# Two gated-expert attention layers with embedding, layer norms and token pooling

A Trainium2 kernel in raw Bass, and a series of changes to it. Each change is traced through the code, then its result is given.

The kernel runs two attention phases over 16 items of 512 tokens, the first with 4 score blocks per head group and the second with 16. `Phase.tokens(n)` lists the work of step n as tokens (kind, item, index), and every engine walks the same list and runs the kinds for which it has a handler. Embedding rows for the first phase are gathered into one buffer, `emb_t`, while in the second phase `W["q"]`, `W["k"]`, `W["v"]` and `W["o"]` are rebuilt per item from expert mixes. Three shared PSUM banks, T, A and B, pass results from TensorE to VectorE and ScalarE. Semaphores order everything: `ready` and `free` count uses of each bank through `ph.use`, `chain` counts linked VectorE steps through `ph.chained`, and the `d_` semaphores count DMAs.

## The inputs

The reference program's inputs, by name, type and shape:

~~~text
x: int32 [16, 512]
L0_tok_emb: float32 [8000, 256]
L0_attn_key: float32 [512, 2, 256]
L0_attn_value: float32 [512, 2, 256]
L0_attn_mag_q: float32 []
L0_attn_dir_q: float32 [256, 256]
L0_attn_A_q: float32 [8, 256]
L0_attn_B_q: float32 [256, 8]
L0_attn_bias_q: float32 [256]
L0_attn_mag_v: float32 []
L0_attn_dir_v: float32 [256, 256]
L0_attn_A_v: float32 [8, 256]
L0_attn_B_v: float32 [256, 8]
L0_attn_bias_v: float32 [256]
L0_attn_k_w: float32 [256, 256]
L0_attn_k_b: float32 [256]
L0_attn_out_w: float32 [256, 256]
L0_attn_out_b: float32 [256]
L0_ffn_gw1: float32 [64, 256]
L0_ffn_gb1: float32 [64]
L0_ffn_gw2: float32 [8, 64]
L0_ffn_gb2: float32 [8]
L0_ffn_qWm: float32 [256, 256]
L0_ffn_qU: float32 [8, 256, 16]
L0_ffn_qS: float32 [8, 16]
L0_ffn_qV: float32 [8, 16, 256]
L0_ffn_qb: float32 [256]
L0_ffn_kWm: float32 [256, 256]
L0_ffn_kU: float32 [8, 256, 16]
L0_ffn_kS: float32 [8, 16]
L0_ffn_kV: float32 [8, 16, 256]
L0_ffn_kb: float32 [256]
L0_ffn_vWm: float32 [256, 256]
L0_ffn_vU: float32 [8, 256, 16]
L0_ffn_vS: float32 [8, 16]
L0_ffn_vV: float32 [8, 16, 256]
L0_ffn_vb: float32 [256]
L0_ffn_oWm: float32 [256, 256]
L0_ffn_oU: float32 [8, 256, 16]
L0_ffn_oS: float32 [8, 16]
L0_ffn_oV: float32 [8, 16, 256]
L0_ffn_ob: float32 [256]
~~~

## The kernel

This version passes the check below. Parts that the changes do not touch are left out, as marked.

~~~python
from contextlib import ExitStack
import numpy as np
import concourse.bass as bass
from concourse import mybir
F32, BF16, I32, U32 = mybir.dt.float32, mybir.dt.bfloat16, mybir.dt.int32, mybir.dt.uint32
ALU, ACT, AX = mybir.AluOpType, mybir.ActivationFunctionType, mybir.AxisListType
P = 128
BATCH, SEQ, D = 16, 512, 256
HEADS, HD = 16, 16
EXPERTS, RANK, GATE_H = 8, 16, 64
DORA_R = 8
TOK = 512
NT = TOK // P
ITEMS = BATCH * SEQ // TOK
KC = D // P
GROUPS, GH = 4, 4
SPLIT = 96
MASK0, MAX0, KALL = 96, 104, 106
SCALE = HD ** -0.5
EPS = 1e-5
FAR = 2.0 ** 40
PARTS = dict(q=(0, 0, 0, 1, 1, 2), k=(2, 0, 1, 0, 1, 0))
ROOT_STEPS = 12
NPROB = 8
def have(m):
    return 0 <= m < ITEMS
def weave(a, b):
    keyed = [((i + 0.5) / len(x), j, i, tok) for j, x in enumerate((a, b)) for i, tok in enumerate(x)]
    return [tok for _, _, _, tok in sorted(keyed, key=lambda e: e[:3])]
class Phase:
    def __init__(self, second):
        self.second = second
        self.blocks = 16 if second else 4
        self.steps = self.blocks // 4
        self.bank_of = dict(x="T", m="T", q0="A", k0="B", ct1="A", o0="B", o1="A", wo="B", q1="A", k1="B",
                            ct0="B", v0="A", v1="B", t0="A", t1="B", wq="A", wk="B", wv="A", pl="B")
        self.chain = dict(ms=1, x=1) if second else dict(ms=1, x=1, pns=2, lns=2, nm=1)
        self.use, self.chained = {}, {}
        count = {"T": 0, "A": 0, "B": 0}
        links = 0
        for n in range(-1, ITEMS + 1):
            for tok in self.tokens(n):
                kind, m, x = tok
                if kind in self.bank_of:
                    count[self.bank_of[kind]] += 1
                    self.use[kind, m, x] = count[self.bank_of[kind]]
                if kind == "M" and x[1] == self.blocks - 1:
                    self.chained["ms", m, x[0]] = links
                    links += self.chain["ms"]
                elif kind in self.chain:
                    self.chained[kind, m, x] = links
                    links += self.chain[kind]
    def roots(self, n):
        return [] if self.second else [("nm", n, i) for i in range(ROOT_STEPS)]
    def first_work(self, n, g):
        items, late, roots = [], [], self.roots(n)
        if g == 0:
            if have(n + 1) and n >= 1:
                items.append(("sw", n + 1, 0))
            items.append(("vc", n, 3))
            if n >= 1:
                items += [("ct1", n - 1, 0), ("o0", n - 1, 0), ("o1", n - 1, 0), ("lns", n - 1, 0)]
                late.append(("st", n - 1, 0))
            if have(n + 2):
                late.append(("pa", n + 2, 0))
        if g == 1:
            if have(n + 1):
                items += [("q1", n + 1, 0), ("k1", n + 1, 0), ("qm", n + 1, 1), ("km", n + 1, 1)]
            items = weave(items, ([("pns", n + 2, 0)] if have(n + 2) else []) + roots[:3])
        if g == 2:
            if have(n + 1):
                items += [("sw", n + 1, 1), ("v0", n + 1, 0), ("v1", n + 1, 0)]
            items = weave(items, roots[3:]) + ([("pna", n + 2, 0)] if have(n + 2) else [])
            late += [("rs", n, 0)] + ([("ps", n + 2, 0)] if have(n + 2) else [])
            if have(n + 3):
                late.append(("prep", n + 3, 0))
            late.append(("rb", n, 0))
        if g == 3:
            items.append(("ct0", n, 0))
            if n >= 1:
                items.append(("lna", n - 1, 0))
            if have(n + 2):
                items += [("t0", n + 2, 0), ("t1", n + 2, 0)]
            if n >= 1:
                items.append(("pl", n - 1, 0))
                late.append(("s2", n - 1, 0))
            if have(n + 2):
                items += [(x, n + 2, 0) for x in ("q0", "k0", "qm", "km")]
            if have(n + 1):
                late += [("vc", n + 1, i) for i in range(3)]
            if have(n + 3):
                late.append(("pg", n + 3, 0))
        return items, late
    def second_work(self, n, g):
        items, late = [], []
        if g == 0:
            items.append(("vc", n, 3))
            if have(n + 1):
                items += [(x, n + 1, 0) for x in ("q0", "k0", "qm", "km")]
                late.append(("sw", n + 1, 0))
            if have(n + 2):
                items.insert(0, ("prep", n + 2, 0))
        if g == 1:
            if n >= 1:
                items += [("ct1", n - 1, 0), ("o0", n - 1, 0), ("o1", n - 1, 0)]
                late.append(("st", n - 1, 0))
            items.append(("wo", n, 0))
        if g == 2:
            items.append(("rs", n, 0))
            if have(n + 1):
                items += [("q1", n + 1, 0), ("k1", n + 1, 0), ("qm", n + 1, 1), ("km", n + 1, 1)]
                late.append(("sw", n + 1, 1))
            late.append(("rb", n, 0))
        if g == 3:
            items.append(("ct0", n, 0))
            if have(n + 1):
                items += [("v0", n + 1, 0), ("v1", n + 1, 0)]
                late += [("vc", n + 1, i) for i in range(3)]
            if have(n + 2):
                items += [(x, n + 2, 0) for x in ("t0", "t1", "wq", "wk", "wv")]
        return items, late
    def tokens(self, n):
        if n == -1:
            prepare = lambda m: ([(x, m, 0) for x in ("prep", "pg", "pa", "ps", "pns")] + self.roots(m - 2)
                                 + [(x, m, 0) for x in ("pna", "t0", "t1")]
                                 + [(x, m, 0) for x in ("wq", "wk", "wv") if self.second])
            half = lambda m, c: [(f"q{c}", m, 0), (f"k{c}", m, 0), ("qm", m, c), ("km", m, c), ("sw", m, c)]
            out = prepare(0) + half(0, 0) + half(0, 1) + [("sr", 0, 0), ("sr", 0, 1), ("v0", 0, 0), ("v1", 0, 0)]
            out += [("vc", 0, 0), ("vc", 0, 1), ("vc", 0, 2), ("sr", 0, 2)] + prepare(1)
            if not self.second:
                out += half(1, 0) + [("prep", 2, 0), ("pg", 2, 0)]
            out += [("M", 0, (g, k)) for g in range(2) for k in range(self.blocks)]
            return out + [("m", 0, 0), ("md", 0, 0)]
        if n == ITEMS:
            out = [("pv", n - 1, (3, self.steps - 1)), ("x", n - 1, 3), ("ct1", n - 1, 0), ("o0", n - 1, 0), ("o1", n - 1, 0)]
            if not self.second:
                out += [("lns", n - 1, 0)] + self.roots(n) + [("lna", n - 1, 0), ("pl", n - 1, 0)]
            return out + [("st", n - 1, 0), ("s2", n - 1, 0)]
        out = []
        for g in range(GROUPS):
            ahead = lambda d: (n + (g + d) // 4, (g + d) % 4)
            before = (n, g - 1) if g else (n - 1, 3)
            started = [tok for tok in [("sr", *ahead(3)), ("md", *ahead(1))] if have(tok[1])]
            more, late = self.second_work(n, g) if self.second else self.first_work(n, g)
            turned = [("x", *before)] if have(before[0]) else []
            items = started + more[:1] + turned + more[1:]
            done = 0
            for k in range(self.blocks):
                out.append(("s", n, (g, k)))
                if k % 4 == 1:
                    step = g * self.steps + k // 4 - 1
                    if step >= 0:
                        out.append(("pv", n, (step // self.steps, step % self.steps)))
                    elif n > 0:
                        out.append(("pv", n - 1, (3, self.steps - 1)))
                if have(ahead(2)[0]):
                    out.append(("M", ahead(2)[0], (ahead(2)[1], k)))
                if k == 0 and have(ahead(1)[0]):
                    out.append(("m", *ahead(1)))
                if k >= 1:
                    upto = (k * len(items)) // (self.blocks - 1)
                    out += items[done:upto]
                    done = upto
            out += late
        return out
    def run(self, engine, handlers):
        def emit(template, reg):
            for kind, m, x in self.tokens(template):
                if kind not in handlers:
                    continue
                if reg is None:
                    value = lambda f, m=m: f(m)
                    item = m
                else:
                    def value(f, m=m):
                        a, b = f(m), f(m + 1)
                        assert a > 0 and f(m + ITEMS - 6) == a + (b - a) * (ITEMS - 6), kind
                        return reg * (b - a) + (a - 2 * (b - a)) if b != a else a
                    item = reg + (m - 2) if m != 2 else reg
# ... lines 180 to 190 left out
def tower(nc, ctx, io, out):
    sb = lambda name, shape, dt: ctx.enter_context(nc.sbuf_tensor(name, shape, dt))
    ps = lambda name: ctx.enter_context(nc.psum_tensor(name, [P, 512], F32))
    sem = lambda name: ctx.enter_context(nc.semaphore(name))
    dram = lambda name, shape, dt: nc.dram_tensor(name, shape, dt, kind="Internal").ap()
# ... lines 196 to 216 left out
    W = {a: sb(f"w_{a}", [P, KC, D], F32) for a in "qkvo"}
# ... lines 218 to 240 left out
    coef_b = {a: sb(f"coef_{a}", [P, 1], F32) for a in "qkvo"}
    sc = [ps("sc0"), ps("sc1")]
    mx = [ps("mx0"), ps("mx1")]
    ctxp = ps("ctxp")
    bank = {"T": ps("bankT"), "A": ps("bankA"), "B": ps("bankB")}
    def rsqrt_steps(eng, dst, var, tmp, y):
        magic = tmp.bitcast(I32)
        steps = [lambda: eng.tensor_scalar(magic, var.bitcast(I32), 1, None, ALU.logical_shift_right),
                 lambda: eng.tensor_scalar(y.bitcast(I32), magic, -1.0, float(0x5F3759DF), ALU.mult, ALU.add)]
        for i in range(3):
            to = dst if i == 2 else y
            steps += [lambda: eng.tensor_tensor(tmp, y, y, ALU.mult),
                      lambda: eng.scalar_tensor_tensor(out=tmp, in0=tmp, scalar=-0.5, in1=var, op0=ALU.mult, op1=ALU.mult),
                      lambda to=to: eng.scalar_tensor_tensor(out=to, in0=tmp, scalar=1.5, in1=y, op0=ALU.add, op1=ALU.mult)]
        return steps
    s_late = sem("su_late_loads")
    def setup():
# ... lines 258 to 268 left out
        with nc.Block() as block:
# ... lines 270 to 301 left out
            def _(pool):
                nc.gpsimd.memset(kstack[MASK0:P], 1.0).then_inc(s_fill, 1)
# ... lines 304 to 306 left out
                def link(ins):
                    links[0] += 1
                    ins.then_inc(s_chain, 1)
                    dve.wait_ge(s_chain, links[0])
# ... lines 311 to 337 left out
            def _(pe):
                pe.wait_ge(s_w, setup.loads)
                for i, a in enumerate("qv"):
                    for c in range(KC):
                        last = nc.tensor.matmul(sc[i][:, c * D:(c + 1) * D], A_t[a][:, c * P:(c + 1) * P], Bt_t[a][:],
                                                start=True, stop=True)
                last.then_inc(s_pe, 1)
                pe.wait_ge(s_set, 2)
                nc.tensor.matmul(mx[0][:, 0:2], ones[:], ssum[:], start=True, stop=True).then_inc(s_pe, 1)
    def attention(second):
        ph = Phase(second)
        NB = ph.blocks
# ... lines 350 to 366 left out
        def hold(eng, semaphore, count):
            eng.wait_ge(semaphore, count)
            if not isinstance(count, int):
                eng.sem_inc(s["waits_done"])
        def before_use(eng, value, kind, x=0):
            first = value(lambda m: ph.use[kind, m, x] - 1)
            if not (isinstance(first, int) and first == 0):
                eng.wait_ge(free[ph.bank_of[kind]], value(lambda m: ph.use[kind, m, x] - 1))
        def wait_bank(eng, value, kind, x=0):
            eng.wait_ge(ready[ph.bank_of[kind]], value(use(kind, x)))
        with nc.Block() as block:
            @block.tensor
            def _(pe):
                mm = nc.tensor.matmul
                def read_out(value, kind, *operands):
                    for x in operands:
                        if ph.bank_of[x] != ph.bank_of[kind]:
                            pe.wait_ge(free[ph.bank_of[x]], value(use(x)))
                def score(m, value, g, k):
# ... lines 386 to 399 left out
                    last.then_inc(s["score_ready"], 1)
                def maximum(m, value, g, k):
                    t, j = divmod(k, 4)
                    if k == 0:
# ... lines 404 to 415 left out
                def values(m, value, g, step):
# ... lines 417 to 432 left out
                    last.then_inc(s["pv_done"], 1)
                def max_rows(m, value, g):
                    before_use(pe, value, "m", g)
                    pe.wait_ge(s["max_split"], value(lambda m: slot(m, g) + 1))
                    rows = bank["T"][0:2 * GH, :].bitcast(BF16)
                    for i in range(NT):
                        last = nc.tensor.transpose(rows[:, i * P:(i + 1) * P], mh[:, i, :, :].rearrange("p a j -> p (a j)"), identb[:])
                    last.then_inc(ready["T"], 1)
                def turn_context(m, value, g):
                    before_use(pe, value, "x", g)
                    pe.wait_ge(s["ctx_copied"], value(lambda m: slot(m, g) + 1))
                    for i in range(NT):
                        last = nc.tensor.transpose(bank["T"][:, i * P:(i + 1) * P], ctxS[:, i * P:(i + 1) * P], ident[:])
                    last.then_inc(ready["T"], 1)
                def turn_normal(c):
                    def f(m, value, _):
                        before_use(pe, value, f"ct{c}")
                        pe.wait_ge(free["T"], value(use("x", 2 * c + 1)))
                        to = bank[ph.bank_of[f"ct{c}"]]
                        for i in range(NT):
                            last = nc.tensor.transpose(to[:, i * P:(i + 1) * P], ctxn[:, i, c * P:(c + 1) * P], ident[:])
                        last.then_inc(ready[ph.bank_of[f"ct{c}"]], 1)
                    return f
# ... lines 456 to 467 left out
                def project_t(a, c):
                    def f(m, value, _):
                        before_use(pe, value, f"{a}{c}")
                        if c == 0:
                            read_out(value, f"{a}{c}", "t0", "t1", *(["w" + a] if second else []))
                        to = bank[ph.bank_of[f"{a}{c}"]]
                        for kc in range(KC):
                            last = mm(to[:], W[a][:, kc, c * P:(c + 1) * P], hnT[:, kc, :], start=(kc == 0), stop=(kc == KC - 1))
                        last.then_inc(ready[ph.bank_of[f"{a}{c}"]], 1)
                    return f
                def project(kind, a, half, src):
                    def f(m, value, _):
                        before_use(pe, value, kind)
# ... lines 481 to 490 left out
                    return f
                def experts(a):
                    def f(m, value, _):
                        before_use(pe, value, "w" + a)
                        pe.wait_ge(s["uc_ready"], value(lambda m: uc_count(m, a)))
                        to = bank[ph.bank_of["w" + a]]
                        for c in range(KC):
                            last = mm(to[:, c * D:(c + 1) * D], vall[a][:, c * P:(c + 1) * P], uc[a][:], start=True, stop=True)
                        last.then_inc(ready[ph.bank_of["w" + a]], 1)
                    return f
                def pool_tokens(m, value, _):
                    before_use(pe, value, "pl")
                    pe.wait_ge(s["hnew_ready"], value(lambda m: m + 1))
                    to = bank[ph.bank_of["pl"]]
                    for c in range(KC):
                        for i in range(NT):
                            last = mm(to[:, c * BATCH:(c + 1) * BATCH], hnew[:, i, c * P:(c + 1) * P], mean_sel[:],
                                      start=(i == 0), stop=(i == NT - 1))
                    last.then_inc(ready[ph.bank_of["pl"]], 1)
                ph.run(pe, dict(s=score, M=maximum, pv=values, m=max_rows, x=turn_context, ct0=turn_normal(0), ct1=turn_normal(1),
                                t0=turn_tokens(0), t1=turn_tokens(1), q0=project_t("q", 0), k0=project_t("k", 0),
# ... lines 512 to 515 left out
            def _(act):
                def exponent(m, value, g, k):
                    block_no = lambda m: slot(m, g) * NB + k
                    at = (g * NB + k) % NPROB
                    act.wait_ge(s["score_ready"], value(lambda m: block_no(m) + 1))
                    if k % 4 == 0 and (not isinstance(m, int) or block_no(m) >= NPROB):
                        act.wait_ge(s["pv_done"], value(lambda m: block_no(m) // 4 - 1))
                    nc.scalar.activation(prob[:, at, :], sc[k % 2][:], ACT.Exp, scale=SCALE).then_inc(s["exp_done"], 1)
                def copy_context(m, value, g, step):
                    if step != ph.steps - 1:
                        return
                    act.wait_ge(s["pv_done"], value(lambda m: (slot(m, g) + 1) * ph.steps))
                    if not isinstance(m, int) or slot(m, g) > 0:
                        act.wait_ge(ready["T"], value(lambda m: ph.use["x", m, g - 1] if g else ph.use["x", m - 1, 3]))
                    nc.scalar.copy(ctxS[:], ctxp[:]).then_inc(s["ctx_copied"], 1)
                def high_part(a, c):
                    def f(m, value, _):
                        wait_bank(act, value, f"{a}{c}")
                        if not isinstance(m, int) or m > 0:
                            act.wait_ge(d_write[c], value(lambda m: 96 * m))
                        nc.scalar.activation(part[a, c, 0][:], bank[ph.bank_of[f"{a}{c}"]][:], ACT.Identity,
                                             bias=bias_col[fam, a][:, c:c + 1]).then_inc(s["qk_high"], 1)
                    return f
                def max_rows(m, value, g):
                    hold(act, free["T"], value(use("m", g)))
                    for a in range(2):
                        act.dma_start(qstack[MAX0 + a:MAX0 + a + 1, g], mrow[a * GH:(a + 1) * GH, :]).then_inc(d_max[g], 16)
                def middle_part(a):
                    def f(m, value, c):
                        act.wait_ge(free[ph.bank_of[f"{a}{c}"]], value(use(f"{a}{c}")))
                        nc.scalar.copy(part[a, c, 1][:], rest[a][:]).then_inc(s["qk_rest"], 1)
                    return f
                def copy_bank(kind, to):
                    def f(m, value, _):
                        wait_bank(act, value, kind)
                        if kind == "ct0" and (not isinstance(m, int) or m > 0):
                            act.wait_ge(ready[ph.bank_of["o1"]], value(lambda m: ph.use["o1", m - 1, 0]))
                        nc.scalar.copy(to, bank[ph.bank_of[kind]][:]).then_inc(free[ph.bank_of[kind]], 1)
                    return f
# ... lines 555 to 559 left out
            def _(dve):
                def linker(value, key):
                    done = [0]
                    def link(ins):
                        done[0] += 1
                        ins.then_inc(s["chain"], 1)
                        k = done[0]
                        hold(dve, s["chain"], value(lambda m: ph.chained[key[0], m, key[1]] + k))
                    return link, done
                def maximum(m, value, g, k):
                    t, j = divmod(k, 4)
                    block_no = lambda m: slot(m, g) * NB + k
                    if k == 0 and (not isinstance(m, int) or slot(m, g) > 0):
                        dve.wait_ge(s["max_split"], value(lambda m: slot(m, g)))
                    dve.wait_ge(s["max_ready"], value(lambda m: block_no(m) + 1))
                    if second:
                        ins = nc.vector.tensor_reduce(mf[:, t, j:j + 1], mx[k % 2][:], AX.X, ALU.max, negate=True)
                    else:
                        ins = nc.vector.tensor_reduce(mf[:, :, j], mx[k % 2][:].rearrange("p (i q) -> p i q", i=NT), AX.X, ALU.max, negate=True)
                    ins.then_inc(s["max_done"], 1)
                    if k == NB - 1:
                        link, done = linker(value, ("ms", g))
                        dve.wait_ge(s["max_done"], value(lambda m: block_no(m) + 1))
                        if not isinstance(m, int) or slot(m, g) > 0:
                            dve.wait_ge(ready["T"], value(lambda m: ph.use["m", m, g - 1] if g else ph.use["m", m - 1, 3]))
                        link(nc.vector.tensor_copy(mh[:, :, 0, :], mf[:]))
                        nc.vector.tensor_tensor(mh[:, :, 1, :], mf[:], mh[:, :, 0, :], ALU.subtract).then_inc(s["max_split"], 1)
                        assert done[0] == ph.chain["ms"]
                def max_rows(m, value, g):
                    wait_bank(dve, value, "m", g)
                    if not isinstance(m, int) or slot(m, g) > 0:
                        dve.wait_ge(d_max[(g - 1) % 4], value(lambda m: 32 * (m + 1 if g else m)))
                    nc.vector.tensor_copy(mrow[:], bank["T"][0:2 * GH, :].bitcast(BF16)[:, 0:TOK]).then_inc(free["T"], 1)
                def normalise(m, value, g):
                    link, done = linker(value, ("x", g))
                    wait_bank(dve, value, "x", g)
                    heads = bank["T"][:].rearrange("p (i j e) -> p i j e", i=NT, j=GH)
                    link(nc.vector.reciprocal(rden[:], heads[:, :, :, HD]))
                    if not isinstance(m, int) or m > 0:
                        dve.wait_ge(ready[ph.bank_of[f"ct{g // 2}"]], value(lambda m: ph.use[f"ct{g // 2}", m - 1, 0]))
                    to = ctxn[:, :, g * 64:(g + 1) * 64].rearrange("p i (j e) -> p i j e", j=GH)
# ... lines 601 to 603 left out
                    last.then_inc(free["T"], 1)
                def rest_part(a, c):
                    kind = f"{a}{c}"
                    def f(m, value, _):
                        dve.wait_ge(s["qk_high"], value(lambda m: 4 * m + piece[kind]))
                        if not isinstance(m, int) or c or m > 0:
                            dve.wait_ge(s["qk_parts"], value(lambda m: 4 * m + piece[kind] - 2))
                        nc.vector.scalar_tensor_tensor(out=rest[a][:], in0=bank[ph.bank_of[kind]][:], scalar=bias_col[fam, a][:, c:c + 1],
                                                       in1=part[a, c, 0][:], op0=ALU.add, op1=ALU.subtract).then_inc(free[ph.bank_of[kind]], 1)
                    return f
                def take_values(kind, half):
                    def f(m, value, _):
                        wait_bank(dve, value, kind)
                        if half == 0 and (not isinstance(m, int) or m > 0):
                            dve.wait_ge(s["v_copied"], value(lambda m: 4 * m))
                        nc.vector.tensor_tensor(vs[:, 2 * half:2 * half + 2, :], bank[ph.bank_of[kind]][:].rearrange("p (i o) -> p i o", i=2),
                                                bias_row[fam, "v"][:].unsqueeze(1).to_broadcast([P, 2, D]), ALU.add).then_inc(free[ph.bank_of[kind]], 1)
                    return f
                def add_residual(kind, half):
                    def f(m, value, _):
                        wait_bank(dve, value, kind)
                        if half == 0:
                            dve.wait_ge(s["res_ready"], value(lambda m: m + 1))
                            if not isinstance(m, int) or m > 0:
                                dve.wait_ge(d_out, value(lambda m: 16 * m))
                        nc.vector.tensor_tensor(hout[:, 2 * half:2 * half + 2, :], bank[ph.bank_of[kind]][:].rearrange("p (i o) -> p i o", i=2),
                                                res[:, 2 * half:2 * half + 2, :], ALU.add).then_inc(free[ph.bank_of[kind]], 1)
                    return f
                def experts(a):
                    kind = "w" + a
                    def f(m, value, _):
                        wait_bank(dve, value, kind)
                        nc.vector.tensor_tensor(W[a][:], bank[ph.bank_of[kind]][:].rearrange("p (c o) -> p c o", c=KC),
                                                main[a][:], ALU.add).then_inc(free[ph.bank_of[kind]], 1)
                    return f
                def statistics(kind, src, at):
                    def f(m, value, _):
                        link, done = linker(value, (kind + "s", 0))
                        if kind == "pn":
                            dve.wait_ge(s["pe_added"], value(lambda m: m + 1))
                        else:
                            dve.wait_ge(free[ph.bank_of["o1"]], value(use("o1")))
                            dve.wait_ge(free[ph.bank_of["o0"]], value(use("o0")))
                        for i in range(NT):
                            ins = nc.vector.bn_stats(stats[kind][:, i, :], src[:, i, :])
                        link(ins)
                        for i in range(NT):
                            ins = nc.vector.bn_aggr(aggr[:, at + i, :], stats[kind][:, i, :])
                        ins.then_inc(s["chain"], 1)
                    return f
                def inverse_root(n, value, i):
                    dve.wait_ge(s["chain"], value(lambda n: ph.chained["nm", n, i - 1] + 1 if i else ph.chained["nm", n, 0]))
                    var = root[:, 3, :]
                    steps = [lambda: nc.vector.tensor_scalar(var, aggr[:, :, 1], EPS, None, ALU.add)]
                    steps += rsqrt_steps(nc.vector, root[:, 0, :], var, root[:, 1, :], root[:, 2, :])
                    assert len(steps) == ROOT_STEPS
                    steps[i]().then_inc(s["chain"], 1)
                def normalise_rows(kind, src, dst, at, done_sem):
                    def f(m, value, _):
                        back = 2 if kind == "pn" else -1
                        dve.wait_ge(s["chain"], value(lambda m: ph.chained["nm", m - back, ROOT_STEPS - 1] + 1))
                        if kind == "pn":
                            if not isinstance(m, int) or m > 0:
                                dve.wait_ge(ready[ph.bank_of["t1"]], value(lambda m: ph.use["t1", m - 1, 0]))
                        elif not isinstance(m, int) or m > 0:
                            dve.wait_ge(d_out2, value(lambda m: 16 * m))
                            dve.wait_ge(ready[ph.bank_of["pl"]], value(lambda m: ph.use["pl", m - 1, 0]))
                        for i in range(NT):
                            ins = nc.vector.tensor_scalar(dst[:, i, :], src[:, i, :], aggr[:, at + i, 0:1], root[:, 0, at + i:at + i + 1],
                                                          ALU.subtract, ALU.mult)
                        ins.then_inc(done_sem, 1)
                    return f
                def pool_tokens(m, value, _):
                    wait_bank(dve, value, "pl")
                    nc.vector.tensor_tensor(pooled[:].rearrange("p c b -> p (c b)"), bank[ph.bank_of["pl"]][:, 0:KC * BATCH],
                                            pooled[:].rearrange("p c b -> p (c b)"), ALU.add).then_inc(free[ph.bank_of["pl"]], 1)
                h = dict(M=maximum, m=max_rows, x=normalise, q0=rest_part("q", 0), k0=rest_part("k", 0), q1=rest_part("q", 1),
                         k1=rest_part("k", 1), v0=take_values("v0", 0), v1=take_values("v1", 1), o0=add_residual("o0", 0),
                         o1=add_residual("o1", 1), wq=experts("q"), wk=experts("k"), wv=experts("v"), wo=experts("o"), pl=pool_tokens)
                if not second:
                    h |= dict(pns=statistics("pn", emb_t, 0), pna=normalise_rows("pn", emb_t, xn, 0, s["xn_ready"]),
                              lns=statistics("ln", hout, NT), lna=normalise_rows("ln", hout, hnew, NT, s["hnew_ready"]),
                              nm=inverse_root)
                ph.run(dve, h)
            @block.gpsimd
            def _(pool):
                def low_part(a):
                    def f(m, value, c):
                        hold(pool, s["qk_rest"], value(lambda m: 4 * m + piece[f"{a}{c}"]))
                        nc.gpsimd.tensor_tensor(part[a, c, 2][:], rest[a][:], part[a, c, 1][:], ALU.subtract).then_inc(s["qk_parts"], 1)
                    return f
                def copy_values(m, value, g):
                    hold(pool, free[ph.bank_of["v1"]], value(use("v1")))
                    if not isinstance(m, int) or m > 0:
                        hold(pool, s["pv_done"], value(lambda m: (slot(m - 1, g) + 1) * ph.steps))
                    for i in range(NT):
                        ins = nc.gpsimd.tensor_copy(vp[:, i, g * GH:(g + 1) * GH, 0:HD],
                                                    vs[:, i, g * 64:(g + 1) * 64].rearrange("p (j e) -> p j e", j=GH))
                    ins.then_inc(s["v_copied"], 1)
                def residual_bias(m, value, _):
                    hold(pool, d_res, value(lambda m: 16 * (m + 1)))
                    nc.gpsimd.tensor_tensor(res[:], res[:], bias_row[fam, "o"][:].unsqueeze(1).to_broadcast([P, NT, D]), ALU.add).then_inc(s["res_ready"], 1)
                def scale_factor(a):
                    def f(m, value, _):
                        if value(lambda m: uc_count(m, a)) != 1 if isinstance(m, int) else True:
                            if not isinstance(m, int) or m > 0:
                                hold(pool, ready[ph.bank_of["w" + a]], value(lambda m: ph.use["w" + a, m - 1, 0]))
                        i = "qkvo".index(a)
                        nc.gpsimd.tensor_copy(coef_b[a][:], coef[:, bass.ds(m, 1), i:i + 1].rearrange("p b x -> p (b x)")).then_inc(s["coef_ready"], 1)
                        hold(pool, s["coef_ready"], value(lambda m: uc_count(m, a)))
                        nc.gpsimd.tensor_scalar(uc[a][:], uall[a][:], coef_b[a][:, 0:1], None, ALU.mult).then_inc(s["uc_ready"], 1)
                    return f
                def embed(m, value, _):
                    hold(pool, d_idx, value(lambda m: 16 * (m + 1)))
                    if not isinstance(m, int) or m > 0:
                        hold(pool, s["xn_ready"], value(lambda m: m))
                        hold(pool, d_h0, value(lambda m: 16 * m))
                    for i in range(NT):
                        pool.indirect_dma_start(out=emb_t[:, i, :], out_offset=None, in_=io["emb"],
                                                in_offset=bass.IndirectOffsetOnAxis(ap=idx_t[:, i:i + 1], axis=0)).then_inc(d_x, 16)
                def add_positions(m, value, _):
                    hold(pool, d_x, value(lambda m: 64 * (m + 1)))
                    hold(pool, d_pe, value(lambda m: 16 * (m + 1)))
                    nc.gpsimd.tensor_tensor(emb_t[:], emb_t[:], pe_t[:], ALU.add).then_inc(s["pe_added"], 1)
                h = dict(qm=low_part("q"), km=low_part("k"), vc=copy_values,
                         rb=residual_bias)
                if second:
                    h |= {"w" + a: scale_factor(a) for a in "qkvo"}
                else:
                    h |= dict(pg=embed, pa=add_positions)
                ph.run(pool, h)
            @block.sync
            def _(sp):
                def write_stack(m, value, c):
                    hold(sp, s["qk_parts"], value(lambda m: 4 * m + 2 * c + 2))
                    if not isinstance(m, int) or m > 0:
                        for g in (2 * c, 2 * c + 1):
                            hold(sp, d_read[g], value(lambda m: 32 * m))
                    for a in "qk":
                        for i in range(3):
                            first, times = PARTS[a].index(i), PARTS[a].count(i)
                            step = PARTS[a].index(i, first + 1) - first if times > 1 else 1
                            rows = stack_dram[a][c, :, first:first + (times - 1) * step + 1:step, :]
                            sp.dma_start(rows, part[a, c, i][:].unsqueeze(1).to_broadcast([P, times, TOK])).then_inc(d_write[c], 16)
                def read_stack(m, value, g):
                    c, heads = g // 2, slice(4 * (g % 2), 4 * (g % 2) + 4)
                    hold(sp, d_write[c], value(lambda m: 96 * (m + 1)))
                    if not isinstance(m, int) or m > 0:
                        hold(sp, s["score_ready"], value(lambda m: (slot(m - 1, g) + 1) * NB))
                    for a, stack in (("k", kstack), ("q", qstack)):
                        rows = stack_dram[a][c].rearrange("(h e) r t -> (e r) h t", h=8)
                        sp.dma_start(stack[0:SPLIT, g], rows[:, heads, :]).then_inc(d_read[g], 16)
                def load_residual(m, value, _):
                    if not isinstance(m, int) or m > 0:
                        hold(sp, free[ph.bank_of["o1"]], value(lambda m: ph.use["o1", m - 1, 0]))
                    if second:
                        src = by_batch(h1_dram)
                    else:
                        src = h0_dram
                        hold(sp, d_h0, value(lambda m: 16 * (m + 1)))
                    sp.dma_start(res[:], src[m]).then_inc(d_res, 16)
                def prepare(m, value, _):
                    if second:
                        if not isinstance(m, int) or m > 0:
                            hold(sp, ready[ph.bank_of["t1"]], value(lambda m: ph.use["t1", m - 1, 0]))
                        sp.dma_start(xn[:], by_batch(xn_dram)[m]).then_inc(d_x, 16)
                        return
                    if not isinstance(m, int) or m > 0:
                        hold(sp, d_x, value(lambda m: 64 * m))
                        hold(sp, s["pe_added"], value(lambda m: m))
                    sp.dma_start(idx_t[:], io["tokens"][m]).then_inc(d_idx, 16)
                    sp.dma_start(pe_t[:], io["c_pe"][m]).then_inc(d_pe, 16)
                def store_embedded(m, value, _):
                    hold(sp, s["pe_added"], value(lambda m: m + 1))
                    sp.dma_start(h0_dram[m], emb_t[:]).then_inc(d_h0, 16)
                def store(m, value, _):
                    hold(sp, free[ph.bank_of["o1"]], value(use("o1")))
                    hold(sp, free[ph.bank_of["o0"]], value(use("o0")))
                    if second:
                        sp.dma_start(out[m].rearrange("(i p) c -> p i c", p=P), hout[:]).then_inc(d_out, 16)
                    else:
                        sp.dma_start(by_item(h1_dram)[m], hout[:]).then_inc(d_out, 16)
                def store_normalised(m, value, _):
                        hold(sp, s["hnew_ready"], value(lambda m: m + 1))
                        sp.dma_start(by_item(xn_dram)[m], hnew[:]).then_inc(d_out2, 16)
                h = dict(sw=write_stack, sr=read_stack, rs=load_residual, prep=prepare, st=store)
                if not second:
                    h |= dict(ps=store_embedded, s2=store_normalised)
                ph.run(sp, h)
                hold(sp, d_out, 16 * ITEMS)
                if not second:
                    hold(sp, d_out2, 16 * ITEMS)
    def gating():
# ... lines 797 to 811 left out
        with nc.Block() as block:
            @block.sync
            def _(sp):
                loads = [(gw1[:], io["g_w1T"].rearrange("(c p) g -> p c g", p=P)), (gb1[:], io["g_b1"]), (gw2[:], io["g_w2T"]),
                         (gb2[:], io["g_b2"].to_broadcast([BATCH, EXPERTS])), (number[:], io["c_number"]), (spread[:], io["c_spread"])]
                for to, of in loads:
                    sp.dma_start(to, of).then_inc(s_l, 16)
                sp.wait_ge(s_late, setup.later)
                gating.loads = 16 * len(loads)
            @block.tensor
            def _(pe):
# ... lines 823 to 826 left out
                pe.wait_ge(s_v, 1)
                nc.tensor.matmul(sc[1][0:BATCH, 0:EXPERTS], hid[:], gw2[:], start=True, stop=True).then_inc(s_p, 1)
                pe.wait_ge(s_v, 12)
                nc.tensor.transpose(mx[0][0:EXPERTS, 0:BATCH], gate[:, 0, :], ident[0:BATCH, 0:BATCH]).then_inc(s_p, 1)
                pe.wait_ge(s_v, 13)
                nc.tensor.matmul(mx[1][:, 0:BATCH], spread[:], gateT[:], start=True, stop=True).then_inc(s_p, 1)
            @block.scalar
            def _(act):
                act.wait_ge(s_v, 4)
                nc.scalar.activation(e2[:, 1:2], e2[:, 0:1], ACT.Exp).then_inc(s_a, 1)
# ... lines 837 to 840 left out
                def link(ins):
                    links[0] += 1
                    ins.then_inc(s_v, 1)
                    dve.wait_ge(s_v, links[0])
# ... lines 845 to 871 left out
def positions():
    pos = np.arange(SEQ, dtype=np.float32)[:, None]
    i = np.arange(D)
    denom = np.power(np.float32(10000.0), (2 * (i // 2)).astype(np.float32) / np.float32(D), dtype=np.float32)
    angle = (pos / denom).astype(np.float32)
    return np.where(i % 2 == 0, np.sin(angle), np.cos(angle)).astype(np.float32)
def kernel(**inputs):
# ... lines 879 to 903 left out
    lay["c_mean"] = np.tile(np.eye(BATCH, dtype=np.float32) / SEQ, (P // BATCH, 1))
    lay["c_pe"] = np.repeat(positions(), BATCH, axis=0).reshape(ITEMS, NT, P, D).transpose(0, 2, 1, 3)
    lay["c_number"] = np.tile(np.arange(EXPERTS, dtype=np.float32), (BATCH, 1))
# ... lines 907 to 909 left out
    for name, v in lay.items():
        v = np.ascontiguousarray(v)
        arrays[f"in_{name}"] = v
        io[name] = nc.dram_tensor(f"in_{name}", v.shape, mybir.dt.from_np(v.dtype), kind="ExternalInput").ap()
    out = nc.dram_tensor("out_0", (BATCH, SEQ, D), F32, kind="ExternalOutput").ap()
# ... lines 915 to 919 left out
~~~

## The check

Each version is built for the chip and then run in the instruction-level simulator with its race detector on. The run must end, and the outputs must be finite and agree with the reference within bounds. A version can fail by a data race (a PSUM bank conflict among them), a semaphore race, a deadlock, NaN or inf, wrong values, a read of memory that it has not written, or a refusal by the build. The simulator fills memory that was never written with NaN and refuses most reads of bytes that still belong to an earlier tile.

## Change 1, to the kernel above

~~~diff
--- before.py
+++ after.py
@@ -66,16 +66,18 @@
         if g == 1:
             if have(n + 1):
                 items += [("q1", n + 1, 0), ("k1", n + 1, 0), ("qm", n + 1, 1), ("km", n + 1, 1)]
-            items = weave(items, ([("pns", n + 2, 0)] if have(n + 2) else []) + roots[:3])
+            items = ([("lns", n - 1, 0)] if n >= 1 else []) + weave(items, roots[:4])
+            if have(n + 3):
+                late.append(("prep", n + 3, 0))
         if g == 2:
             if have(n + 1):
                 items += [("sw", n + 1, 1), ("v0", n + 1, 0), ("v1", n + 1, 0)]
-            items = weave(items, roots[3:]) + ([("pna", n + 2, 0)] if have(n + 2) else [])
-            late += [("rs", n, 0)] + ([("ps", n + 2, 0)] if have(n + 2) else [])
+            items = weave(items, roots[4:]) + ([("pna", n + 2, 0)] if have(n + 2) else [])
+            late += [("rs", n, 0), ("rb", n, 0)]
+        if g == 3:
             if have(n + 3):
-                late.append(("prep", n + 3, 0))
-            late.append(("rb", n, 0))
-        if g == 3:
+                items.append(("pg", n + 3, 0))
+                late.append(("pa", n + 3, 0))
             items.append(("ct0", n, 0))
             if n >= 1:
                 items.append(("lna", n - 1, 0))
@@ -88,8 +90,6 @@
                 items += [(x, n + 2, 0) for x in ("q0", "k0", "qm", "km")]
             if have(n + 1):
                 late += [("vc", n + 1, i) for i in range(3)]
-            if have(n + 3):
-                late.append(("pg", n + 3, 0))
         return items, late
     def second_work(self, n, g):
         items, late = [], []
@@ -105,6 +105,8 @@
                 items += [("ct1", n - 1, 0), ("o0", n - 1, 0), ("o1", n - 1, 0)]
                 late.append(("st", n - 1, 0))
             items.append(("wo", n, 0))
+            if have(n + 1) and n >= 0:
+                items.append(("wv", n + 1, 0))
         if g == 2:
             items.append(("rs", n, 0))
             if have(n + 1):
@@ -117,18 +119,18 @@
                 items += [("v0", n + 1, 0), ("v1", n + 1, 0)]
                 late += [("vc", n + 1, i) for i in range(3)]
             if have(n + 2):
-                items += [(x, n + 2, 0) for x in ("t0", "t1", "wq", "wk", "wv")]
+                items += [(x, n + 2, 0) for x in ("t0", "t1", "wq", "wk")]
         return items, late
     def tokens(self, n):
         if n == -1:
             prepare = lambda m: ([(x, m, 0) for x in ("prep", "pg", "pa", "ps", "pns")] + self.roots(m - 2)
                                  + [(x, m, 0) for x in ("pna", "t0", "t1")]
-                                 + [(x, m, 0) for x in ("wq", "wk", "wv") if self.second])
+                                 + [(x, m, 0) for x in ("wq", "wk", "wv")[:3 - m] if self.second])
             half = lambda m, c: [(f"q{c}", m, 0), (f"k{c}", m, 0), ("qm", m, c), ("km", m, c), ("sw", m, c)]
             out = prepare(0) + half(0, 0) + half(0, 1) + [("sr", 0, 0), ("sr", 0, 1), ("v0", 0, 0), ("v1", 0, 0)]
             out += [("vc", 0, 0), ("vc", 0, 1), ("vc", 0, 2), ("sr", 0, 2)] + prepare(1)
             if not self.second:
-                out += half(1, 0) + [("prep", 2, 0), ("pg", 2, 0)]
+                out += half(1, 0) + [("prep", 2, 0), ("pg", 2, 0), ("pa", 2, 0)]
             out += [("M", 0, (g, k)) for g in range(2) for k in range(self.blocks)]
             return out + [("m", 0, 0), ("md", 0, 0)]
         if n == ITEMS:
~~~

The change moves `prep` and `wv` to other groups and `pg` to the items of group 3, adds a second `lns` in group 1 and `pa` for item n + 3 and for item 2 in the prologue, and drops the loop's `pns` and `ps` tokens. Two things are to be checked: whether `store_embedded` is issued for every item, so that `d_h0` reaches each count `load_residual` awaits, and whether `add_positions` runs exactly once per item on `emb_t`.

`("ps", ...)` now stands only in `prepare(0)` and `prepare(1)`, so `store_embedded` runs for items 0 and 1 and `d_h0` stops at 32. `load_residual` for item 2 holds for `16 * (m + 1)` = 48, and before it `embed` for item 3 holds for `16 * m` = 48, which would stall Pool in group 3 of n = 0. The dropped `pns` also leaves items 2 to 15 without statistics.

The prologue's last tokens with an SP or Pool handler are `("prep", 2, 0), ("pg", 2, 0), ("pa", 2, 0)`. Group 0 keeps `late.append(("pa", n + 2, 0))`, which at n = 0 names item 2 again. Both adds hold for `d_x` at 192 and `d_pe` at 48, so the second finds its holds already met. Between them Pool has only `vc` for group 3 of item 0, which holds for a `free` count raised by VectorE.

Nothing there waits on `pe_added`. The Trainium skill, page "GPSIMD Engine Reference", states that completion gates whoever waits on the instruction's semaphore and does not hold back the next Pool instruction. The second add reads `emb_t` unordered after the first one's write, in group 0 of n = 0, before Pool's stall, and it adds the positions twice.

Verdict: it fails with a data race.

Result: the version failed with a data race.

~~~text
RaceCondition: Single-core race (core 0)
READ(emb_t) without proper synchronization with prior op WRITE(emb_t) which is Pool instruction #39, but this READ is only synchronized with Pool instructions through #34.
Prior Instruction I-4545 :  PL TensorTensor wait:S[a_d_pe]>=48 out=[dt.float32@emb_t_set:[[1024, 128], [1, 1024]]] in=[dt.float32@emb_t_set:[[1024, 128], [1, 1024]], dt.float32@pe_t_set:[[1024, 128], [1, 1024]]] op=AluOpType.add  update:S[a_pe_added]++1
Current Instruction I-4553 :  PL TensorTensor wait:S[a_d_pe]>=48 out=[dt.float32@emb_t_set:[[1024, 128], [1, 1024]]] in=[dt.float32@emb_t_set:[[1024, 128], [1, 1024]], dt.float32@pe_t_set:[[1024, 128], [1, 1024]]] op=AluOpType.add  update:S[a_pe_added]++1
~~~

## Change 2, to the kernel above

~~~diff
--- before.py
+++ after.py
@@ -128,7 +128,7 @@
             out = prepare(0) + half(0, 0) + half(0, 1) + [("sr", 0, 0), ("sr", 0, 1), ("v0", 0, 0), ("v1", 0, 0)]
             out += [("vc", 0, 0), ("vc", 0, 1), ("vc", 0, 2), ("sr", 0, 2)] + prepare(1)
             if not self.second:
-                out += half(1, 0) + [("prep", 2, 0), ("pg", 2, 0)]
+                out += half(1, 0) + [("prep", 2, 0), ("pg", 2, 0), ("pa", 2, 0)]
             out += [("M", 0, (g, k)) for g in range(2) for k in range(self.blocks)]
             return out + [("m", 0, 0), ("md", 0, 0)]
         if n == ITEMS:
~~~

The change adds a `pa` token for item 2 to the first phase's prologue, after `prep` and `pg` for that item. Two things are to be checked: whether `add_positions` runs exactly once on item 2's rows in `emb_t`, given the `pa` in group 0, and whether `pe_added` reaches `m + 1` only once item m's sum is complete.

Group 0 of `first_work` keeps `late.append(("pa", n + 2, 0))`, and at n = 0 that token is item 2. The prologue has just emitted `pa` for item 2 as well. Both calls of `add_positions` hold for `d_x` at 64 * 3 = 192 and `d_pe` at 16 * 3 = 48, so the second finds its holds met. Between them Pool runs only `vc` for group 3 of item 0, whose hold is a `free` count raised by VectorE.

No wait on `pe_added` separates the adds. The Trainium skill, page "GPSIMD Engine Reference", says consecutive Pool instructions are no barrier and that completion gates only what waits on the semaphore. The second `tensor_tensor` reads `emb_t` unordered after the first one's write.

`pe_added` reaches 3 after the first add, which releases `statistics` for item 2 while the second add is still to write. It then reaches 4, item 3's threshold, before item 3 is gathered. These faults come later: `pns` stands in group 1, whereas the repeated add sits in group 0 and awaits no VectorE work of the loop. Item 2's rows also receive their positions twice.

Verdict: it fails with a data race.

Result: the version failed with a data race.

~~~text
RaceCondition: Single-core race (core 0)
READ(emb_t) without proper synchronization with prior op WRITE(emb_t) which is Pool instruction #39, but this READ is only synchronized with Pool instructions through #34.
Prior Instruction I-4536 :  PL TensorTensor wait:S[a_d_pe]>=48 out=[dt.float32@emb_t_set:[[1024, 128], [1, 1024]]] in=[dt.float32@emb_t_set:[[1024, 128], [1, 1024]], dt.float32@pe_t_set:[[1024, 128], [1, 1024]]] op=AluOpType.add  update:S[a_pe_added]++1
Current Instruction I-4544 :  PL TensorTensor wait:S[a_d_pe]>=48 out=[dt.float32@emb_t_set:[[1024, 128], [1, 1024]]] in=[dt.float32@emb_t_set:[[1024, 128], [1, 1024]], dt.float32@pe_t_set:[[1024, 128], [1, 1024]]] op=AluOpType.add  update:S[a_pe_added]++1
~~~

## Change 3, to the kernel above

~~~diff
--- before.py
+++ after.py
@@ -47,7 +47,8 @@
                 if kind == "M" and x[1] == self.blocks - 1:
                     self.chained["ms", m, x[0]] = links
                     links += self.chain["ms"]
-                elif kind in self.chain:
+                elif kind == "ux" or kind in self.chain and kind != "x":
+                    kind = kind.lstrip("u")
                     self.chained[kind, m, x] = links
                     links += self.chain[kind]
     def roots(self, n):
@@ -120,6 +121,21 @@
                 items += [(x, n + 2, 0) for x in ("t0", "t1", "wq", "wk", "wv")]
         return items, late
     def tokens(self, n):
+        out, pending = [], []
+        for tok in self.work(n):
+            kind = tok[0]
+            due = [p for p in pending if kind in ("lns", "ct0", "ct1") or not have(n) or p[1] and kind not in ("pv", "M")
+                   or self.bank_of.get(kind) == self.bank_of[p[0][0]]]
+            upto = max([pending.index(p) + 1 for p in due], default=0)
+            out += [("u" + k, m, x) for (k, m, x), _ in pending[:upto]]
+            pending = pending[upto:]
+            if kind == "s":
+                pending = [(p, True) for p, _ in pending]
+            out.append(tok)
+            if kind in self.bank_of and kind not in ("t0", "t1", "ct0", "ct1"):
+                pending.append((tok, False))
+        return out + [("u" + k, m, x) for (k, m, x), _ in pending]
+    def work(self, n):
         if n == -1:
             prepare = lambda m: ([(x, m, 0) for x in ("prep", "pg", "pa", "ps", "pns")] + self.roots(m - 2)
                                  + [(x, m, 0) for x in ("pna", "t0", "t1")]
@@ -677,9 +693,10 @@
                     wait_bank(dve, value, "pl")
                     nc.vector.tensor_tensor(pooled[:].rearrange("p c b -> p (c b)"), bank[ph.bank_of["pl"]][:, 0:KC * BATCH],
                                             pooled[:].rearrange("p c b -> p (c b)"), ALU.add).then_inc(free[ph.bank_of["pl"]], 1)
-                h = dict(M=maximum, m=max_rows, x=normalise, q0=rest_part("q", 0), k0=rest_part("k", 0), q1=rest_part("q", 1),
-                         k1=rest_part("k", 1), v0=take_values("v0", 0), v1=take_values("v1", 1), o0=add_residual("o0", 0),
-                         o1=add_residual("o1", 1), wq=experts("q"), wk=experts("k"), wv=experts("v"), wo=experts("o"), pl=pool_tokens)
+                h = dict(M=maximum, um=max_rows, ux=normalise, uq0=rest_part("q", 0), uk0=rest_part("k", 0), uq1=rest_part("q", 1),
+                         uk1=rest_part("k", 1), uv0=take_values("v0", 0), uv1=take_values("v1", 1), uo0=add_residual("o0", 0),
+                         uo1=add_residual("o1", 1), uwq=experts("q"), uwk=experts("k"), uwv=experts("v"), uwo=experts("o"),
+                         upl=pool_tokens)
                 if not second:
                     h |= dict(pns=statistics("pn", emb_t, 0), pna=normalise_rows("pn", emb_t, xn, 0, s["xn_ready"]),
                               lns=statistics("ln", hout, NT), lna=normalise_rows("ln", hout, hnew, NT, s["hnew_ready"]),
~~~

The change wraps the token list so that VectorE's bank-reading handlers run at later `u` tokens, while other engines keep their places. Two things are to be checked: whether each deferred handler raises `free` before any VectorE wait that depends, through another engine, on that bank, and whether `chained` counts `normalise`'s link where `ux` now puts it among the increments of `chain`.

`pending` is flushed by prefix, so `u` tokens keep the order of their plain tokens. A token on the same bank flushes first, which puts each `free` increment ahead of that bank's next `before_use`. `lns`, whose `statistics` holds VectorE's only waits on `free`, flushes everything; so do `ct0` and `ct1`, where TensorE awaits `free["T"]`.

Past an `s`, only `pv` and `M` may overtake a pending token, and `s`, `pv` and `M` are not keys of `bank_of`. ScalarE's `middle_part` awaits `free` at `qm`. There the q and k handlers are already flushed or, in group 3 of the first phase, sit behind the group's last `M` with no further `M` before them. `md` comes after the `um` it awaits, and `pns`, `nm`, `pna` and `lna`, which may also pass a pending token before an `s`, await VectorE's own chain or work of earlier groups. No circle forms.

`__init__` walks the wrapped list. `kind != "x"` skips the plain token, and `kind.lstrip("u")` files `ux` under `x` with one link. In group 1 of the first phase at n = 0, `ux` falls after `pns` (2 links), one root step (1) and the last `M` (1), four links past `x`. `normalise` runs at that same `ux`, so `chained` equals the increments made before it.

Verdict: it passes the check.

Result: the version passed the check.
